# A change to a kernel

A Trainium2 kernel in raw Bass for eight cores. Each change is traced through the code before it is run; then its result is given, and at the end why.

## The inputs

The reference program's inputs, by name, type and shape, before any split over the cores:

~~~text
x: float32 [32, 100, 512]
ctx_4096: float32 [32, 1444, 512]
L0_attn_attn_qkvw: float32 [512, 1536]
L0_attn_attn_qkvb: float32 [1536]
L0_attn_attn_ow: float32 [512, 512]
L0_attn_attn_ob: float32 [512]
L0_xattn_wq: float32 [512, 512]
L0_xattn_wk: float32 [128, 512]
L0_xattn_wv: float32 [128, 512]
L0_xattn_wo: float32 [512, 512]
L0_xattn_ln_w: float32 [512]
L0_ffn_gate_wq: int32 [1792, 512]
L0_ffn_gate_scale: float32 [1792]
L0_ffn_up_wq: int32 [1792, 512]
L0_ffn_up_scale: float32 [1792]
L0_ffn_down_wq: int32 [512, 1792]
L0_ffn_down_scale: float32 [512]
~~~

## The kernel

This version passes the check below. Parts that the changes do not touch are left out, as marked.

~~~python
from contextlib import ExitStack
import concourse.bass as bass
from concourse import mybir
F32 = mybir.dt.float32
F32R = mybir.dt.float32r
I32 = mybir.dt.int32
ALU = mybir.AluOpType
ACT = mybir.ActivationFunctionType
AX = mybir.AxisListType
CORES, ALL_BATCHES = 8, 32
BATCH, SEQ, HID = ALL_BATCHES // CORES, 100, 512
TOK = BATCH * SEQ
# ... lines 13 to 16 left out
FFN = 1792
EARLY = 12
P = 128
CH = HID // P
# ... lines 21 to 33 left out
PAIRS = 2
HALVES = KV // (2 * PAIRS)
GROUPS = 2 * PAIRS
PARTS = BATCH * HALVES
COLS = 2 * REP * SEQ
FULL, REST = divmod(COLS, P)
PER_PAIR = FULL * UNITS + 1
# ... lines 41 to 44 left out
MROW_DMAS = 2 * (PAIRS + 1)
KST_DMAS = 2 * TERMS
QST_DMAS = 2 * TERMS + TERMS
def triple(nc, out, lhs, rhs):
    last = None
    for n, ((ah, al), (bh, bl)) in enumerate(zip(lhs, rhs)):
        nc.tensor.matmul(out, ah, bh, start=n == 0, stop=False)
        nc.tensor.matmul(out, ah, bl, start=False, stop=False)
        last = nc.tensor.matmul(out, al, bh, start=False, stop=n == len(lhs) - 1)
# ... lines 54 to 56 left out
        for r, kind in enumerate((0, 0, 1)):
# ... lines 58 to 62 left out
        for r, kind in enumerate((0, 1, 0)):
# ... lines 64 to 76 left out
def maximum(n):
    h, rest = divmod(n, MAXIMA)
    pair, rest = divmod(rest, PER_PAIR)
# ... lines 80 to 86 left out
        at = (UNITS - 1 - unit) * REST
# ... lines 88 to 212 left out
def encode(nc, x, xT, ctxT, wqkv, bqk, bv, wout, bout, wqT, lnw, wkvT, head_mask, stage, xT_f, bv_b, bqk_b, mask, prob, xT_h, xT_l, w_h, w_l, xb,
# ... lines 214 to 223 left out
    with ExitStack() as ctx:
        def sb(name, shape, dt):
            return ctx.enter_context(nc.sbuf_tensor("e_" + name, shape, dt))
        def sem(name):
            return ctx.enter_context(nc.semaphore("e_" + name))
# ... lines 229 to 245 left out
        oT_h = sb("oT_h", [P, CH, SEQ], F32R)
# ... lines 247 to 267 left out
        ps_x = ctx.enter_context(nc.psum_tensor("e_ps_x", [P, 2, 512], F32))
# ... lines 269 to 302 left out
        oT_high = sem("oT_high")
# ... lines 304 to 321 left out
        mhi_done = sem("mhi_done")
# ... lines 323 to 326 left out
        before = [None, None, ("keys", CH - 1), ("queries", CH - 1), ("values", BATCH - 1)]
# ... lines 328 to 341 left out
        def highs(n):
# ... lines 343 to 351 left out
        def _(sp):
# ... lines 353 to 429 left out
        def _(pe):
# ... lines 431 to 439 left out
            def features(step, slot, tokens=slice(0, TOK)):
                out, full = use(step)
                some_features(out[:, tokens], step[1], slot, tokens).then_inc(full, 1)
            def hidden(step, left, slot):
                out, full = use(step)
                triple(nc, out[0:SEQ, :], left, [(w_h[:, slot, c, :], w_l[:, slot, c, :]) for c in range(CH)]).then_inc(full, 1)
            def turn_rows(step, src):
                out, full = use(step)
# ... lines 448 to 464 left out
            def turn(step):
                _, b, n, j = step
                if j % 2 == 0:
                    pe.wait_ge(exp_done, 2 * (2 * b + n) + j // 2 + 1)
                out, full = use(step)
# ... lines 470 to 481 left out
            def tokens(step):
                _, b, n = step
                pe.wait_ge(o_read, 2 * b + n + 1)
                out, full = use(step)
# ... lines 486 to 505 left out
            def turn_values(step):
# ... lines 507 to 509 left out
                out, full = use(step)
# ... lines 511 to 516 left out
            for s in schedule:
# ... lines 518 to 548 left out
                elif step == "max":
# ... lines 550 to 552 left out
                    _, pair, tile, unit = maximum(at[0])
                    out, full = use(s)
                    scores_to_reduce(nc, out, qst0[:, pair, :], qrest0[:, pair, :], kst0[:, pair, :], tile, unit).then_inc(full, 1)
                elif step == "turn_maxima":
                    pe.wait_ge(nmax_done, 1)
                    out, full = use(s)
                    nc.tensor.transpose(out[0:PAIRS * FULL, 0:P], nmax[:, :], ident[:, :])
                    nc.tensor.transpose(out[0:PAIRS, P:P + UNITS * REST], prest[:, :], ident[0:UNITS * REST, 0:UNITS * REST]
                                        ).then_inc(full, 1)
# ... lines 562 to 568 left out
        def _(act):
            def weights(piece, *half):
# ... lines 571 to 573 left out
                for h in half or range(2):
                    n = half_of(piece, h)
                    act.wait_ge(w_in[n % 2], 16 * (n // 2 + 1))
                    nc.scalar.copy(w_h[:, slot, 2 * h:2 * h + 2, :], stage[:, n % 2, :].rearrange("p (c n) -> p c n", c=2)).then_inc(w_high, 1)
            def turn(step):
                _, b, n, j = step
# ... lines 580 to 582 left out
                nc.scalar.copy(pT[:, j % 2], tokens4(ps_x[0:SEQ, ring.bank(step), :])).then_inc(x_read[ring.bank(step)], 1)
            for s in schedule:
# ... lines 585 to 587 left out
                elif step == "inputs":
                    rows = slice(2 * at[0], 2 * at[0] + 2)
                    act.wait_ge(xT_in[at[0]], 16)
                    nc.scalar.copy(xT_h[:, rows, :], xT_f[:, rows, :]).then_inc(in_high, 1)
                elif step == "ctx_weights":
                    act.wait_ge(w_in[CTX_HALF % 2], 16 * (CTX_HALF // 2 + 1))
                    nc.scalar.copy(wkv_h[:, :, :], stage[:, CTX_HALF % 2, :].rearrange("p (c n) -> p c n", c=CH)).then_inc(w_high, 1)
                elif step == "split" and not on_pool(at[0]):
# ... lines 596 to 601 left out
                    nc.scalar.copy(cx_h[:, n % CX, 0:w], cx_f[:, n % CF, 0:w]).then_inc(act_high, 1)
                elif step == "ctx_read":
# ... lines 604 to 608 left out
                    nc.scalar.copy(kp_l[:, u % 2, 0:w], ps_k[:, 0:w]).then_inc(k_read, 1)
                    if u > 0:
                        wait_full(act, ("ctx_turned", u - 1))
                    nc.scalar.copy(vT[:, 0:w], ps_v[:, 0:w]).then_inc(vT_done, 1)
# ... lines 613 to 627 left out
                elif step == "weigh" and at[2] == QUADS - 1:
                    b, n, _ = at
# ... lines 630 to 632 left out
                    nc.scalar.copy(oT[:, n, :].rearrange("p (j q) -> p j q", j=QUADS), ps_o).then_inc(o_read, 1)
                elif step == "tokens_turned":
# ... lines 635 to 639 left out
                    nc.scalar.copy(oT_h[:, :, :], tokens4(ps_x[:, ring.bank(s), :])).then_inc(oT_high, 1)
                elif step == "norm":
# ... lines 642 to 644 left out
                    nc.scalar.activation(hn[:, :], x1[:, at[0] % 2, :], ACT.Square, scale=HID ** -0.5,
                                         accum_out=ssq[:, :]).then_inc(ssq_done, 1)
                elif step == "normed_turned":
                    wait_full(act, s)
                    nc.scalar.copy(xT_h[:, :, batch(at[0])], tokens4(ps_x[:, ring.bank(s), :])).then_inc(hT_high, 1)
# ... lines 650 to 654 left out
        def _(dve):
# ... lines 656 to 662 left out
            def softmax(b, n):
                for two in range(2):
# ... lines 665 to 669 left out
                    nc.vector.tensor_reduce(m, s, AX.X, ALU.max).then_inc(max_done, 1)
                    dve.wait_ge(max_done, i + 1)
                    if b > 0:
                        wait_full(dve, ("turn", b - 1, n, QUADS - 1))
                    nc.vector.tensor_tensor(prob[:, n, heads, :].rearrange("p (r h) k -> p r h k", r=2), s,
                                            m.unsqueeze(3).to_broadcast([SEQ, 2, 4, SEQ]), ALU.subtract).then_inc(s_read, 1)
            def turn(step):
                _, b, n, j = step
# ... lines 678 to 681 left out
            def tokens(step):
                _, b, n = step
# ... lines 684 to 693 left out
            for s in schedule:
# ... lines 695 to 714 left out
                elif step == "queries":
                    m = at[0]
                    wait_full(dve, s)
                    nc.vector.tensor_scalar(qT[:, m, :], ps_x[:, ring.bank(s), 0:TOK], bqk_b[:, m:m + 1], SCALE, ALU.add,
                                            ALU.mult).then_inc(x_read[ring.bank(s)], 1)
# ... lines 720 to 733 left out
                elif step == "tokens_turned":
                    dve.wait_ge(oT_high, at[0] + 1)
# ... lines 736 to 749 left out
                elif step == "norm":
                    b = at[0]
                    dve.wait_ge(rstd_done, b + 1)
                    nc.vector.tensor_scalar(x1[:, b % 2, :], x1[:, b % 2, :], mv[:, 0:1], rstd[:, :], ALU.subtract, ALU.mult).then_inc(x1_done, 1)
                elif step == "rms":
# ... lines 755 to 758 left out
                    nc.vector.scalar_tensor_tensor(hn[:, :], x1[:, b % 2, :], rrms[:, :], lnw_b[:, :], ALU.mult, ALU.mult).then_inc(hn_done, 1)
# ... lines 760 to 763 left out
                elif step == "early_queries":
                    m = at[0]
                    dve.wait_ge(q0_high, m + 1)
                    nc.vector.scalar_tensor_tensor(q0_l[:, m, :], ps_x[:, ring.bank(s), 0:SEQ], SCALE, q0_h[:, m, :].bitcast(F32),
                                                   ALU.mult, ALU.subtract).then_inc(x_read[ring.bank(s)], 1)
                elif step == "max":
                    n = at[0]
                    _, pair, tile, unit = maximum(n)
                    scores = ps_x[:, ring.bank(s), :]
                    wait_full(dve, s)
                    if tile < FULL:
                        nc.vector.reduce_max(pmax[:, pair, tile, unit:unit + 1], scores[:, 0:UN[unit]], AX.X).then_inc(x_read[ring.bank(s)], 1)
                    else:
                        nc.vector.reduce_max(prest[:, pair:pair + 1], scores[0:UNITS * REST, 0:UR], AX.X).then_inc(x_read[ring.bank(s)], 1)
# ... lines 778 to 782 left out
                elif step == "turn_maxima":
                    turned = ps_x[0:PAIRS * FULL, ring.bank(s), 0:P]
                    rest = ps_x[0:PAIRS, ring.bank(s), P:P + UNITS * REST].rearrange("p (u c) -> p c u", u=UNITS)
                    wait_full(dve, s)
                    nc.vector.tensor_copy(mrow_h[:, :], turned).then_inc(mhi_done, 1)
                    nc.vector.tensor_reduce(nrest[:, :], rest, AX.X, ALU.max, negate=True).then_inc(nrest_done, 1)
                    dve.wait_ge(mhi_done, 1)
                    dve.wait_ge(nrest_done, 1)
                    nc.vector.tensor_tensor(mrow_l[:, :], turned, mrow_h[:, :].bitcast(F32), ALU.subtract).then_inc(x_read[ring.bank(s)], 1)
# ... lines 792 to 795 left out
        def _(pool):
# ... lines 797 to 803 left out
            for step, *at in schedule:
                if step == "split":
# ... lines 806 to 813 left out
                    if on_pool(n):
                        pool.wait_ge(pool_high, highs(n))
                    else:
                        pool.wait_ge(act_high, highs(n))
# ... lines 818 to 835 left out
                elif step == "second_keys":
                    wait_full(pool, ("turn", BATCH - 1, 1, QUADS - 1))
                    nc.gpsimd.memset(kst1[:, :, :].bitcast(F32), 1.0).then_inc(kst1_ones, 1)
                elif step == "scores" and at[1] == 1:
# ... lines 840 to 842 left out
                    nc.gpsimd.tensor_tensor(xb[:, b % 2, :], xb[:, b % 2, :], bout_b[:, :], ALU.add).then_inc(xb_done, 1)
                elif step == "project":
                    b = at[0]
                    pool.wait_ge(mv_done, b + 1)
                    nc.gpsimd.tensor_tensor(ve[:, :], mv[:, 1:2], eps[:, :], ALU.add).then_inc(ve_done, 1)
                    pool.wait_ge(ve_done, b + 1)
                    nc.gpsimd.tensor_tensor(rstd[:, :], ve[:, :], half[:, :], ALU.pow).then_inc(rstd_done, 1)
                elif step == "norm":
                    b = at[0]
                    pool.wait_ge(ssq_done, b + 1)
                    nc.gpsimd.tensor_tensor(me[:, :], ssq[:, :], eps[:, :], ALU.add).then_inc(me_done, 1)
                    pool.wait_ge(me_done, b + 1)
                    nc.gpsimd.tensor_tensor(rrms[:, :], me[:, :], half[:, :], ALU.pow).then_inc(rrms_done, 1)
def attend(nc, vaug, kst0, kst1, qst0, qrest0, kst1_in, kst1_ones, first_mrow_in, xT_h, xT_l, wq_h, wq_l, qparts, kparts, x1_in, wo, gate_in, up_in, down_in, size_scratch, x2, x2T_h, x2T_l, gate_h, up_h, low_flag):
    with ExitStack() as ctx:
        def sb(name, shape, dt):
            return ctx.enter_context(nc.sbuf_tensor("c_" + name, shape, dt))
        def sem(name):
            return ctx.enter_context(nc.semaphore("c_" + name))
# ... lines 862 to 867 left out
        TILES = FFN // P
        PIECES = [("wo", c, None) for c in range(CH)] + [(kind, tile, src) for tile in range(TILES) for kind, src in
                                                          (("gate", gate_in), ("up", up_in), ("down", down_in))]
        STAGES = 3
        LOW_AT, FLAG_AT = 7 * KT + 4, 7 * KT + 9
        def square_at(i):
            return 8 + (i - CH) * 19 // 10
        def to_keep(i):
            kind, at, _ = PIECES[i]
            return kind == "wo" or kind != "down" and at < EARLY
        def kept(i):
            return sum(to_keep(n) for n in range(i + 1))
        LARGE = float(2 ** 23)
        MX = 3
# ... lines 882 to 885 left out
        pmax = sb("pmax", [P, 2, PAIRS, FULL, UNITS], F32)
        prest = sb("prest", [UNITS * REST, 2, PAIRS], F32)
        nmax = sb("nmax", [P, PAIRS * FULL], F32)
        nrest = sb("nrest", [PAIRS, REST], F32)
        mrow_h = sb("mrow_h", [PAIRS * FULL, P], F32R)
        mrow_l = sb("mrow_l", [PAIRS * FULL, P], F32R)
# ... lines 892 to 895 left out
        otok = sb("otok", [SEQ, HALVES, HID // HALVES], F32)
        oT_h = sb("oT_h", [P, CH, SEQ], F32R)
        oT_l = sb("oT_l", [P, CH, SEQ], F32R)
        wo_h = sb("wo_h", [P, CH, HID], F32R)
        wo_l = sb("wo_l", [P, CH, HID], F32R)
        x1 = sb("x1", [SEQ, HID], F32)
        stats = sb("stats", [SEQ, 6], F32)
        mv = sb("mv", [SEQ, 2], F32)
        ve = sb("ve", [SEQ, 1], F32)
        rstd = sb("rstd", [SEQ, 1], F32)
# ... lines 906 to 913 stand in the diff
        ident = sb("ident", [P, P], F32)
        q_h, q_l = x2T_h, x2T_l
        zeros = qrest0[0:1, :, :].rearrange("p a n -> p (a n)")
        ps_st = ctx.enter_context(nc.psum_tensor("c_ps_st", [P, PAIRS, 2, 512], F32))
        ps_mx = ctx.enter_context(nc.psum_tensor("c_ps_mx", [P, MX, 512], F32))
        ps_pv = ctx.enter_context(nc.psum_tensor("c_ps_pv", [P, 512], F32))
        zeroed = sem("zeroed")
        const_done = sem("const_done")
        q_zeroed = [sem(f"q_zeroed{b}") for b in range(QB)]
# ... lines 923 to 926 left out
        q_sent = sem("q_sent")
# ... lines 928 to 931 left out
        m_full = sem("m_full")
        mhi_done = sem("mhi_done")
# ... lines 934 to 936 left out
        mrow_in = sem("mrow_in")
# ... lines 938 to 943 left out
        oT_full = sem("oT_full")
        oT_high = sem("oT_high")
        proj_full = sem("proj_full")
        x1_in_sb = sem("x1_in")
        stats_done = sem("stats_done")
        mv_done = sem("mv_done")
        ve_done = sem("ve_done")
        rstd_done = sem("rstd_done")
        x2_done = sem("x2_done")
        x2T_full = sem("x2T_full")
        x2T_high = sem("x2T_high")
        piece_in = [sem(f"piece_in{i}") for i in range(STAGES)]
# ... lines 956 to 961 stand in the diff
        size_most_done = sem("size_most_done")
        low_flag_done = sem("low_flag_done")
        def taken_by(s):
            if s < KT - LEAD:
                return MAXIMA + AHEAD + max(0, -(-(s + 1) * (MAXIMA - AHEAD) // (KT - LEAD)))
            return min(PARTS * MAXIMA, MAXIMA + -(-(s + 1 + LEAD) * MAXIMA // KT))
        def taken(s):
            return range(taken_by(s - 1), taken_by(s))
        def maxima_of(s):
            return next((h for h in range(1, PARTS) if taken_by(s - 2) < MAXIMA * (h + 1) <= taken_by(s - 1)), None)
        def step_work(s):
            h, k = divmod(s, KT)
            now = [("max", n) for n in taken(s)]
            parts = [now[0:1], now[1:2], now[2:3], now[3:]]
            if maxima_of(s):
                parts[1] = parts[1] + [("turn", maxima_of(s))]
            if k == 1 and h > 0:
                parts[2] = [("out", h - 1)] + parts[2]
            if h % HALVES == 0 and h > 0 and k in AFTER:
                parts[2] = [(AFTER[k], h // HALVES - 1)] + parts[2]
            if s in (LOW_AT, FLAG_AT):
                parts[2] = parts[2] + [("low" if s == LOW_AT else "flag", 0)]
            return parts
        AFTER = {2: "o_turned", 4: "proj", 6: "norm", 7: "x2_turned"}
        NO_BANK = ("norm", "low", "flag")
        last = [("out", PARTS - 1)] + [(kind, BATCH - 1) for kind in AFTER.values()]
# ... lines 988 to 990 left out
        in_turn = first + [use for s in range(STEPS) for part in step_work(s) for use in part] + last
        place = {use: i for i, use in enumerate(use for use in in_turn if use[0] not in NO_BANK)}
        def loads(n, slots):
            return n // slots + (n % slots > 0)
        def load_piece(queue, i):
            kind, at, src = PIECES[i]
            if kind == "wo":
                queue.dma_start(stage[:, i % STAGES, :].bitcast(F32), wo[:, at, :]).then_inc(piece_in[i % STAGES], 16)
            else:
                queue.dma_start(stage[:, i % STAGES, :], src[at]).then_inc(piece_in[i % STAGES], 16)
        block = ctx.enter_context(nc.Block())
        @block.sync
        def _(sp):
# ... lines 1004 to 1009 left out
            def load_queries(b):
                if b == 1:
                    sp.wait_ge(q_sent, 2 * 16 * CH)
# ... lines 1013 to 1018 left out
            def load_maxima(h):
                b, part = divmod(h, HALVES)
                sp.wait_ge(mx_read, place["turn", h] + 1)
                sp.wait_ge(mrest_done, h)
                load_maxima_rows(nc.sync, qst[b % QB], part, (mrow_h, mrest_h), (mrow_l, mrest_l), mrow_in)
            def load_x1(b):
                if b > 0:
                    sp.wait_ge(mx_read, place["proj", b - 1] + 1)
                sp.dma_start(x1[:, :], x1_in[b]).then_inc(x1_in_sb, 16)
            def load_pieces(pieces):
                for i in pieces:
                    if i >= STAGES:
                        sp.wait_ge(piece_kept, i - STAGES + 1)
                    load_piece(nc.sync, i)
            def send_queries(m):
                sp.wait_ge(mx_read, place["features", m] + 1)
                for part, q in enumerate((q_h, q_l)):
                    sp.dma_start(qparts[part, 1:, m].rearrange("b p t -> p b t"),
                                 q[:, m, SEQ:TOK].bitcast(F32).rearrange("p (b t) -> p b t", t=SEQ)).then_inc(q_sent, 16)
            load_pieces(range(STAGES))
# ... lines 1039 to 1043 left out
            load_pieces(range(STAGES, STAGES + CH))
            for h in range(PARTS):
# ... lines 1046 to 1054 left out
                if h == LOW_AT // KT:
                    sp.wait_ge(size_col_done, 1)
                    sp.dma_start(size_scratch, size_col[:, :]).then_inc(size_out, 16)
# ... lines 1058 to 1060 left out
        def _(pe):
            def to_bank(use):
                i = place[use]
                if i >= MX:
                    pe.wait_ge(mx_read, i - MX + 1)
                return i % MX
            def take_maximum(n):
                h, pair, tile, unit = maximum(n)
# ... lines 1069 to 1085 left out
            def turn_maxima(h):
                pe.wait_ge(nmax_done, h)
                bank = to_bank(("turn", h))
                nc.tensor.transpose(ps_mx[0:PAIRS * FULL, bank, 0:P], nmax[:, :], ident[:, :])
                nc.tensor.transpose(ps_mx[0:PAIRS, bank, P:P + UNITS * REST], prest[:, h % 2, :],
                                    ident[0:UNITS * REST, 0:UNITS * REST]).then_inc(m_full, 1)
            def scores(s, pair):
                h, k = divmod(s, KT)
                if k == 0 and pair == 0:
                    if h == 0:
                        pe.wait_ge(first_mrow_in, 16 * MROW_DMAS)
                    else:
                        pe.wait_ge(mrow_in, 16 * MROW_DMAS * h)
                if s > 0:
                    pe.wait_ge(exp_done[pair], s)
                for group in range(2):
                    done = nc.tensor.matmul(ps_st[0:KTN[k], pair, group, 0:REP * SEQ], kst[h % SLOTS][:, pair, K0[k]:K0[k] + KTN[k]],
                                            qst[h // HALVES % QB][:, h % HALVES * PAIRS + pair, group * REP * SEQ:(group + 1) * REP * SEQ],
                                            start=True, stop=True)
                done.then_inc(st_full[pair], 1)
            def values(s):
# ... lines 1107 to 1110 left out
                for pair in range(PAIRS):
                    pe.wait_ge(exp_done[pair], s + 1)
# ... lines 1113 to 1116 left out
            def turn_outputs(h):
                pe.wait_ge(pv_read, h + 1)
                bank = to_bank(("out", h))
                for i in range(REP):
                    done = nc.tensor.transpose(ps_mx[0:SEQ, bank, i * P:(i + 1) * P], oT[:, i * SEQ:(i + 1) * SEQ], ident[:, :])
                done.then_inc(o_full, 1)
            def turn_rows(step, src, full):
                bank = to_bank(step)
                for c in range(CH):
                    done = nc.tensor.transpose(ps_mx[:, bank, c * SEQ:(c + 1) * SEQ], src[:, c * P:(c + 1) * P], ident[0:SEQ, 0:SEQ])
                done.then_inc(full, 1)
            def turn_tokens(b):
                pe.wait_ge(mx_read, place["out", HALVES * b + HALVES - 1] + 1)
                turn_rows(("o_turned", b), otok[:, :, :].rearrange("p a n -> p (a n)"), oT_full)
            def project(b):
                pe.wait_ge(mx_read, place["o_turned", b] + 1)
                if b == 0:
                    pe.wait_ge(piece_kept, CH)
                bank = to_bank(("proj", b))
                triple(nc, ps_mx[0:SEQ, bank, :], [(oT_h[:, c, :], oT_l[:, c, :]) for c in range(CH)],
                       [(wo_h[:, c, :], wo_l[:, c, :]) for c in range(CH)]).then_inc(proj_full, 1)
            def turn_normed(b):
                pe.wait_ge(x2_done, b + 1)
                turn_rows(("x2_turned", b), x2[:, b, :], x2T_full)
            def nothing(at):
                pass
            fill = {"features": features, "max": take_maximum, "turn": turn_maxima, "out": turn_outputs, "o_turned": turn_tokens, "proj": project,
                    "x2_turned": turn_normed, "norm": nothing, "low": nothing, "flag": nothing}
# ... lines 1145 to 1148 left out
            for s in range(STEPS + 1):
                parts = step_work(s) if s < STEPS else [[]] * 4
# ... lines 1151 to 1160 left out
                for kind, at in parts[3]:
                    fill[kind](at)
            for kind, at in last:
                fill[kind](at)
        @block.scalar
        def _(act):
            def read_output(h):
                act.wait_ge(pv_done, KT * (h + 1))
# ... lines 1169 to 1174 stand in the diff
                    act.wait_ge(st_full[pair], s + 1)
                    if s >= 2:
# ... lines 1177 to 1196 stand in the diff
                h, pair, tile, unit = maximum(n)
                bank = place["max", n] % MX
                dve.wait_ge(mx_full, n - MAXIMA + 1)
                if n % MAXIMA == 0 and h > 2:
                    dve.wait_ge(m_full, h - 2)
                if tile < FULL:
                    out, scores = pmax[:, h % 2, pair, tile, unit:unit + 1], ps_mx[:, bank, 0:UN[unit]]
                else:
                    out, scores = prest[:, h % 2, pair:pair + 1], ps_mx[0:UNITS * REST, bank, 0:UR]
                nc.vector.reduce_max(out, scores, AX.X).then_inc(mx_read, 1)
                if n % MAXIMA == MAXIMA - 1:
                    dve.wait_ge(mx_read, place["max", n] + 1)
                    if h > 1:
                        dve.wait_ge(m_full, h - 1)
                    nc.vector.tensor_reduce(nmax[:, :].rearrange("p (a t) -> p a t", a=PAIRS), pmax[:, h % 2], AX.X, ALU.max,
                                            negate=True).then_inc(nmax_done, 1)
            def split_features(m):
                scores = ps_mx[:, place["features", m] % MX, 0:TOK - SEQ]
                dve.wait_ge(f_full, m + 1)
                nc.vector.tensor_scalar(q_h[:, m, SEQ:TOK], scores, SCALE, None, ALU.mult).then_inc(q_high, 1)
                dve.wait_ge(q_high, m + 1)
                nc.vector.scalar_tensor_tensor(q_l[:, m, SEQ:TOK], scores, SCALE, q_h[:, m, SEQ:TOK].bitcast(F32),
                                               ALU.mult, ALU.subtract).then_inc(mx_read, 1)
            def split_maxima(h):
                bank = place["turn", h] % MX
                turned = ps_mx[0:PAIRS * FULL, bank, 0:P]
                rest = ps_mx[0:PAIRS, bank, P:P + UNITS * REST].rearrange("p (u c) -> p c u", u=UNITS)
# ... lines 1224 to 1230 stand in the diff
                nc.vector.tensor_tensor(mrow_l[:, :], turned, mrow_h[:, :].bitcast(F32), ALU.subtract).then_inc(mx_read, 1)
                nc.vector.tensor_copy(mrest_h[:, :], nrest[:, :]).then_inc(mrest_high, 1)
                dve.wait_ge(mrest_high, h)
                nc.vector.tensor_tensor(mrest_l[:, :], nrest[:, :], mrest_h[:, :].bitcast(F32), ALU.subtract).then_inc(mrest_done, 1)
            def outputs(h):
                o = ps_mx[0:SEQ, place["out", h] % MX, :].rearrange("p (i c v) -> p i c v", i=REP, c=GROUPS)
                dve.wait_ge(o_full, h + 1)
                if h > 0:
                    dve.wait_ge(mx_read, place["out", h - 1] + 1)
                nc.vector.reciprocal(rsum[:, :].rearrange("p (i c) -> p i c", i=REP), o[:, :, :, HD]).then_inc(rsum_done, 1)
                dve.wait_ge(rsum_done, h + 1)
                b, part = divmod(h, HALVES)
                if b > 0:
                    dve.wait_ge(oT_full, b)
                nc.vector.tensor_tensor(otok[:, part].rearrange("p (c i d) -> p i c d", c=GROUPS, i=REP), o[:, :, :, 0:HD],
                                        rsum[:, :].rearrange("p (i c) -> p i c", i=REP).unsqueeze(3).to_broadcast([SEQ, REP, GROUPS, HD]),
                                        ALU.mult).then_inc(mx_read, 1)
            def split_turned(step, full, high_done, high, low):
# ... lines 1249 to 1255 stand in the diff
                if b > 0:
                    dve.wait_ge(proj_full, b)
                split_turned(("o_turned", b), oT_full, oT_high, oT_h[:, :, :], oT_l[:, :, :])
            def split_normed(b):
                tokens = slice(b * SEQ, (b + 1) * SEQ)
                if b == 0:
                    dve.wait_ge(q_sent, 2 * 16 * CH)
                split_turned(("x2_turned", b), x2T_full, x2T_high, x2T_h[:, :, tokens], x2T_l[:, :, tokens])
            def residual(b):
                dve.wait_ge(proj_full, b + 1)
                dve.wait_ge(x1_in_sb, 16 * (b + 1))
                nc.vector.tensor_tensor(x2[:, b, :], ps_mx[0:SEQ, place["proj", b] % MX, :], x1[:, :], ALU.add).then_inc(mx_read, 1)
                dve.wait_ge(mx_read, place["proj", b] + 1)
                nc.vector.bn_stats(stats[:, :], x2[:, b, :]).then_inc(stats_done, 1)
                dve.wait_ge(stats_done, b + 1)
                if b > 0:
                    dve.wait_ge(x2_done, b)
                nc.vector.bn_aggr(mv[:, :], stats[:, :]).then_inc(mv_done, 1)
            def norm(b):
# ... lines 1275 to 1282 stand in the diff
                dve.wait_ge(size_most_done, 1)
                nc.vector.tensor_scalar(low_flag[:, :], size_most[:, :], LARGE, None, ALU.is_gt).then_inc(low_flag_done, 1)
            read = {"features": split_features, "max": take_maximum, "turn": split_maxima, "out": outputs, "o_turned": split_tokens, "proj": residual,
                    "norm": norm, "x2_turned": split_normed, "low": low_parts, "flag": low_parts_flag}
            for kind, at in in_turn:
                read[kind](at)
        @block.gpsimd
        def _(pool):
            identity(nc, pool, ident[:, :], zeroed).then_inc(const_done, 1)
# ... lines 1292 to 1300 left out
            def keep(i):
                kind, at, _ = PIECES[i]
                pool.wait_ge(piece_in[i % STAGES], 16 * (i // STAGES + 1))
                if kind != "wo":
                    if at == 0:
                        pool.wait_ge(f_full, CH)
                    high = gate_h if kind == "gate" else up_h
                    nc.gpsimd.tensor_copy(high[:, at, :], stage[:, i % STAGES, :]).then_inc(piece_kept, 1)
                    return
                piece = stage[:, i % STAGES, :].bitcast(F32)
# ... lines 1311 to 1316 stand in the diff
                pool.wait_ge(ve_done, b + 1)
                nc.gpsimd.tensor_tensor(rstd[:, :], ve[:, :], minus_half[:, :], ALU.pow).then_inc(rstd_done, 1)
            def before_piece(b):
                step = (b + 1) * HALVES * KT + next(k for k, kind in AFTER.items() if kind == "proj")
                return next((i for i in range(CH, len(PIECES)) if square_at(i) >= step + 4), len(PIECES))
            for i in range(len(PIECES)):
                for b in range(BATCH):
                    if before_piece(b) == i:
# ... lines 1325 to 1330 stand in the diff
def feed_forward(nc, y, down_h, x2, x2T_h, x2T_l, gate_h, up_h, low_flag, gate_in, gscale, up_in, uscale, down_in, dscale, y_out):
    with ExitStack() as ctx:
        def sb(name, shape, dt):
            return ctx.enter_context(nc.sbuf_tensor("f_" + name, shape, dt))
        def sem(name):
            return ctx.enter_context(nc.semaphore("f_" + name))
        TILES = FFN // P
        PIECES = 3
        STAGES = 4
        WEIGHTS = []
        for tile in range(TILES):
            WEIGHTS.append(("down", tile))
            late = EARLY + tile // 2
            if late < TILES:
                WEIGHTS.append((("gate", "up")[tile % 2], late))
        ready = {weight: n + 1 for n, weight in enumerate(WEIGHTS)}
        stage = sb("stage", [P, STAGES, HID], I32)
        late_h = sb("late_h", [P, 2, TILES - EARLY, HID], F32R)
        raw = sb("raw", [P, 2, PIECES, HID], I32)
        lows = sb("lows", [P, 2, PIECES, HID], F32R)
        gs = sb("gs", [P, TILES], F32)
        us = sb("us", [P, TILES], F32)
        ds = sb("ds", [SEQ, HID], F32)
# ... lines 1354 to 1368 left out
        w_in = [sem(f"w_in{i}") for i in range(STAGES)]
        w_high = sem("w_high")
        raw_in = [[sem(f"raw_in{i}_{k}") for k in range(PIECES)] for i in range(2)]
# ... lines 1372 to 1389 left out
        def high(kind, tile):
            if kind == "down":
                return down_h[:, tile, :]
            if tile >= EARLY:
                return late_h[:, ("gate", "up").index(kind), tile - EARLY, :]
            return (gate_h if kind == "gate" else up_h)[:, tile, :]
# ... lines 1396 to 1400 left out
        KINDS = ("gate", "up", "down")
# ... lines 1402 to 1406 left out
        def _(sp):
            def load_weights(n):
                kind, tile = WEIGHTS[n]
                if n >= STAGES:
                    sp.wait_ge(w_high, n - STAGES + 1)
                sp.dma_start(stage[:, n % STAGES, :], sources[kind][tile]).then_inc(w_in[n % STAGES], 16)
# ... lines 1413 to 1417 left out
            with sp.If(some_low(sp)):
                for tile in range(TILES):
                    for piece, kind in enumerate(KINDS):
                        if tile >= 2:
                            sp.wait_ge(low_done, (tile - 2) * PIECES + piece + 1)
# ... lines 1423 to 1434 left out
        def _(pe):
            def tiles(low):
                def weights(tile, piece):
                    wait_ready(pe, KINDS[piece], tile)
                    if low:
                        pe.wait_ge(low_done, tile * PIECES + piece + 1)
# ... lines 1441 to 1455 left out
                def outputs(tile):
                    w_high, w_low = weights(tile, 2)
                    pe.wait_ge(hid_split, tile + 1)
                    for b in range(BATCH):
                        tokens = slice(b * SEQ, (b + 1) * SEQ)
                        first, last = tile == 0, tile == TILES - 1
# ... lines 1462 to 1479 left out
        def _(act):
            def make_ready(n):
                act.wait_ge(w_in[n % STAGES], 16 * (n // STAGES + 1))
                nc.scalar.copy(high(*WEIGHTS[n]), stage[:, n % STAGES, :]).then_inc(w_high, 1)
# ... lines 1484 to 1492 left out
        def _(dve):
            def tiles(low):
                for tile in range(TILES):
# ... lines 1496 to 1508 left out
                    nc.vector.scalar_tensor_tensor(hid[:, i, :], ps_u[:, i, 0:TOK], us[:, tile:tile + 1], act_g[:, i, :],
                                                   ALU.mult, ALU.mult).then_inc(hid_done, 1)
# ... lines 1511 to 1521 left out
            def norm(b):
                dve.wait_ge(rstd_done, b + 1)
                nc.vector.tensor_scalar(y[:, b, :], y[:, b, :], mv[:, b, 0:1], rstd[:, b:b + 1], ALU.subtract, ALU.mult).then_inc(out_done, 1)
# ... lines 1525 to 1530 left out
            for b in range(BATCH + 2):
                if b < BATCH:
                    dve.wait_ge(y_full, b + 1)
                    nc.vector.tensor_tensor(y[:, b, :], ps_y[0:SEQ, b, :], ds[:, :], ALU.mult).then_inc(y_scaled, 1)
# ... lines 1535 to 1539 left out
        def _(pool):
# ... lines 1541 to 1543 left out
            for b in range(BATCH + 1):
                if b < BATCH:
                    pool.wait_ge(y_scaled, b + 1)
                    nc.gpsimd.tensor_tensor(y[:, b, :], y[:, b, :], x2[:, b, :], ALU.add).then_inc(y_added, 1)
                if b > 0:
                    pool.wait_ge(mv_done, b)
                    nc.gpsimd.tensor_tensor(ve[:, b - 1:b], mv[:, b - 1, 1:2], eps[:, :], ALU.add).then_inc(ve_done, 1)
                    pool.wait_ge(ve_done, b)
                    nc.gpsimd.tensor_tensor(rstd[:, b - 1:b], ve[:, b - 1:b], minus_half[:, :], ALU.pow).then_inc(rstd_done, 1)
def program(nc, x, xT, ctxT, wqkv, bqk, bv, wout, bout, wqT, lnw, wkvT, head_mask, wo, gate, gscale, up, uscale, down, dscale, y):
    def scratch(name, shape, dt):
        return nc.dram_tensor(name, shape, dt, kind="Internal").ap()
# ... lines 1556 to 1559 left out
    with ExitStack() as ctx:
        def sb(name, shape, dt):
            return ctx.enter_context(nc.sbuf_tensor(name, shape, dt))
        vaug = sb("vaug", [KTW, BATCH, KT, KV, VW], F32)
        with ExitStack() as before:
            def early(name, shape):
                return before.enter_context(nc.sbuf_tensor(name, shape, F32))
            y_sb = early("y_sb", [SEQ, BATCH, HID])
            down_h = before.enter_context(nc.sbuf_tensor("f_down_h", [P, FFN // P, HID], F32R))
        with ExitStack() as before:
            stage = early("e_stage", [P, 2, 2 * HID])
# ... lines 1571 to 1581 left out
        mrow_h = sb("mrow0_h", [PAIRS * FULL, P], F32R)
# ... lines 1583 to 1587 left out
        mrow_in = ctx.enter_context(nc.semaphore("mrow0_in"))
# ... lines 1589 to 1594 left out
        gate_h = sb("gate_h", [P, EARLY, HID], F32R)
        up_h = sb("up_h", [P, EARLY, HID], F32R)
# ... lines 1597 to 1602 left out
        x2T_h = sb("x2T_h", [P, CH, TOK], F32R)
# ... lines 1604 to 1633 left out
        "gate": a["L0_ffn_gate_wq"].reshape(tiles, P, CH, P).transpose(0, 3, 2, 1).reshape(tiles, P, HID),
        "gscale": a["L0_ffn_gate_scale"].reshape(tiles, P).T,
        "up": a["L0_ffn_up_wq"].reshape(tiles, P, CH, P).transpose(0, 3, 2, 1).reshape(tiles, P, HID),
# ... lines 1637 to 1643 left out
        for core in range(CORES):
# ... lines 1645 to 1650 left out
~~~

## The check

Each version is built for the chip and then run in the instruction-level simulator with its race detector on. The run must end, and the outputs must be finite and agree with the reference within bounds. A version can fail by a data race, a semaphore race, a deadlock, NaN or inf, wrong values, a read of memory that it has not written, or a refusal by the build. The simulator fills memory that was never written with NaN and refuses most reads of bytes that still belong to an earlier tile. The race detector takes semaphore waits and drains, with what follows from them, as order. Queue order serves between TensorE's matmuls and transposes, except in the row-tile case below; on another engine it does not order a compute instruction's write after an earlier compute instruction's read, whatever the distance. It also counts as data races, when nothing orders them, two engines on one PSUM bank and 32-partition quadrant, reads included; two matmuls from different row tiles of one tiling mode into one bank and quadrant; and two Pool instructions in which different Q7 cores both read or both write the same 16 partitions, the cores being counted from each operand's start partition. A wait on an engine's compute instruction covers its earlier compute instructions. Most reads of SBUF or PSUM bytes last written under another tensor's name are refused, padding included.

## Change 1, to the kernel above

~~~diff
--- before.py
+++ after.py
@@ -906,8 +906,7 @@
         minus_half = sb("minus_half", [SEQ, 1], F32)
         eps = sb("eps", [SEQ, 1], F32)
         stage = sb("stage", [P, STAGES, HID], I32)
-        squares = sb("squares", [P, HID], F32)
-        size = sb("size", [P, TILES * 3], F32)
+        sizes = sb("sizes", [P, HID], F32)
         size_col = sb("size_col", [P, 1], F32)
         size_row = sb("size_row", [1, P], F32)
         size_most = sb("size_most", [1, 1], F32)
@@ -956,6 +955,8 @@
         wo_high = sem("wo_high")
         piece_kept = sem("piece_kept")
         squared = sem("squared")
+        measured = sem("measured")
+        piece_cast = sem("piece_cast")
         size_col_done = sem("size_col_done")
         size_out = sem("size_out")
         size_in = sem("size_in")
@@ -1169,6 +1170,24 @@
                 if h > 0:
                     act.wait_ge(o_full, h)
                 nc.scalar.copy(oT[:, :], ps_pv[:, 0:REP * SEQ]).then_inc(pv_read, 1)
+            def maxima_high(h):
+                act.wait_ge(m_full, h)
+                if h > 1:
+                    act.wait_ge(mrow_in, 16 * MROW_DMAS * (h - 1))
+                nc.scalar.copy(mrow_h[:, :], ps_mx[0:PAIRS * FULL, place["turn", h] % MX, 0:P]).then_inc(mhi_done, 1)
+            def turned_high(step, full, high_done, high):
+                kind, b = step
+                act.wait_ge(full, b + 1)
+                nc.scalar.copy(high, ps_mx[:, place[step] % MX, 0:CH * SEQ].rearrange("p (c q) -> p c q", c=CH)).then_inc(high_done, 1)
+            def tokens_high(b):
+                if b > 0:
+                    act.wait_ge(proj_full, b)
+                turned_high(("o_turned", b), oT_full, oT_high, oT_h[:, :, :])
+            def normed_high(b):
+                if b == 0:
+                    act.wait_ge(q_sent, 2 * 16 * CH)
+                turned_high(("x2_turned", b), x2T_full, x2T_high, x2T_h[:, :, b * SEQ:(b + 1) * SEQ])
+            highs = {"o_turned": tokens_high, "x2_turned": normed_high}
             for s in range(STEPS):
                 h, k = divmod(s, KT)
                 for pair in range(PAIRS):
@@ -1177,20 +1196,22 @@
                         act.wait_ge(pv_done, s - 1)
                     nc.scalar.activation(prob[0:KTN[k], s % 2, 2 * pair:2 * pair + 2, :], ps_st[0:KTN[k], pair, :, 0:REP * SEQ],
                                          ACT.Exp).then_inc(exp_done[pair], 1)
+                    if pair == 0 and maxima_of(s):
+                        maxima_high(maxima_of(s))
                 if k == 0 and h > 0:
                     read_output(h - 1)
+                for kind, at in step_work(s)[2]:
+                    if kind in ("o_turned", "x2_turned"):
+                        highs[kind](at)
                 for i in range(CH, len(PIECES)):
                     if square_at(i) + 1 == s and i + STAGES < len(PIECES):
-                        act.wait_ge(squared, i - CH + 1)
+                        act.wait_ge(measured, i - CH + 1)
                         act.wait_ge(piece_kept, kept(i))
                         load_piece(nc.scalar, i + STAGES)
-                    if square_at(i) == s:
-                        act.wait_ge(piece_in[i % STAGES], 16 * (i // STAGES + 1))
-                        if i > CH:
-                            act.wait_ge(squared, i - CH)
-                        nc.scalar.activation(squares[:, :], stage[:, i % STAGES, :], ACT.Square, accum_out=size[:, i - CH:i - CH + 1]
-                                             ).then_inc(squared, 1)
             read_output(PARTS - 1)
+            for kind, at in last:
+                if kind in ("o_turned", "x2_turned"):
+                    highs[kind](at)
         @block.vector
         def _(dve):
             def take_maximum(n):
@@ -1224,7 +1245,6 @@
                 dve.wait_ge(m_full, h)
                 if h > 1:
                     dve.wait_ge(mrow_in, 16 * MROW_DMAS * (h - 1))
-                nc.vector.tensor_copy(mrow_h[:, :], turned).then_inc(mhi_done, 1)
                 nc.vector.tensor_reduce(nrest[:, :], rest, AX.X, ALU.max, negate=True).then_inc(nrest_done, 1)
                 dve.wait_ge(mhi_done, h)
                 dve.wait_ge(nrest_done, h)
@@ -1249,7 +1269,6 @@
                 kind, b = step
                 turned = ps_mx[:, place[step] % MX, 0:CH * SEQ].rearrange("p (c q) -> p c q", c=CH)
                 dve.wait_ge(full, b + 1)
-                nc.vector.tensor_copy(high, turned).then_inc(high_done, 1)
                 dve.wait_ge(high_done, b + 1)
                 nc.vector.tensor_tensor(low, turned, high.bitcast(F32), ALU.subtract).then_inc(mx_read, 1)
             def split_tokens(b):
@@ -1275,8 +1294,8 @@
                 dve.wait_ge(rstd_done, b + 1)
                 nc.vector.tensor_scalar(x2[:, b, :], x2[:, b, :], mv[:, 0:1], rstd[:, :], ALU.subtract, ALU.mult).then_inc(x2_done, 1)
             def low_parts(_):
-                dve.wait_ge(squared, len(PIECES) - CH)
-                nc.vector.reduce_max(size_col[:, :], size[:, :], AX.X).then_inc(size_col_done, 1)
+                dve.wait_ge(measured, len(PIECES) - CH)
+                nc.vector.reduce_max(size_col[:, :], sizes[:, :], AX.X).then_inc(size_col_done, 1)
             def low_parts_flag(_):
                 dve.wait_ge(size_in, 16)
                 nc.vector.reduce_max(size_most[:, :], size_row[:, :], AX.X).then_inc(size_most_done, 1)
@@ -1311,6 +1330,24 @@
                 nc.gpsimd.tensor_copy(wo_h[:, at, :], piece).then_inc(wo_high, 1)
                 pool.wait_ge(wo_high, at + 1)
                 nc.gpsimd.tensor_tensor(wo_l[:, at, :], piece, wo_h[:, at, :].bitcast(F32), ALU.subtract).then_inc(piece_kept, 1)
+            def measure(i):
+                kind, at, _ = PIECES[i]
+                n = i - CH
+                squares = stage[:, i % STAGES, :].bitcast(F32)
+                whole = {"gate": gate_h, "up": up_h}[kind][:, at, :].bitcast(F32) if to_keep(i) else squares
+                if to_keep(i):
+                    pool.wait_ge(piece_kept, kept(i))
+                else:
+                    pool.wait_ge(piece_in[i % STAGES], 16 * (i // STAGES + 1))
+                    nc.gpsimd.tensor_copy(whole, stage[:, i % STAGES, :]).then_inc(piece_cast, 1)
+                    pool.wait_ge(piece_cast, n + 1 - kept(i) + CH)
+                if n > 0:
+                    pool.wait_ge(measured, n)
+                nc.gpsimd.tensor_tensor(squares if n > 0 else sizes[:, :], whole, whole, ALU.mult
+                                        ).then_inc(squared if n > 0 else measured, 1)
+                if n > 0:
+                    pool.wait_ge(squared, n)
+                    nc.gpsimd.tensor_tensor(sizes[:, :], sizes[:, :], squares, ALU.add).then_inc(measured, 1)
             def deviation(b):
                 pool.wait_ge(mv_done, b + 1)
                 nc.gpsimd.tensor_tensor(ve[:, :], mv[:, 1:2], eps[:, :], ALU.add).then_inc(ve_done, 1)
@@ -1325,6 +1362,8 @@
                         deviation(b)
                 if to_keep(i):
                     keep(i)
+                if i >= CH:
+                    measure(i)
             for b in range(BATCH):
                 if before_piece(b) == len(PIECES):
                     deviation(b)
~~~

### Trace

1. Hunks in order.
   - Tensors: `squares` and `size` go, `sizes` [P, HID] F32 comes.
   - Semaphores: `measured` and `piece_cast` are added.
   - ACT: `maxima_high`, `turned_high`, `tokens_high`, `normed_high` and the `highs` table are added. They read `ps_mx`, write `mrow_h`, `oT_h`, `x2T_h`, and increment `mhi_done`, `oT_high`, `x2T_high`.
   - ACT loop: `maxima_high` runs after the pair 0 Exp, and `highs` run after `read_output`. The reload waits on `measured`, and the Square activation goes. `last` is walked at the end.
   - DVE: the `mrow_h` copy and the `high` copy go. `low_parts` waits on `measured` and reads `sizes`.
   - Pool: `measure(i)` is added, called for i >= CH.

2. Tensors. `squares` was 2048 bytes per partition and `size` 14·3·4 = 168 (TILES = 1792/128 = 14). `sizes` is 2048, so space shrinks by 168 bytes. Two semaphores are added against the 256 on the core, of which some are reserved. The running total cannot be formed here.

3. `maxima_high`, write side. For h = 1 ACT waits `m_full` >= 1 and writes `mrow_h`. For h = 2 it also waits `mrow_in` >= 16·MROW_DMAS, the DMAs of h = 1. Can this write overtake the DVE read of `mrow_h` for h = 1? `load_maxima(1)` waits `mx_read` >= place["turn", 1] + 1, which the `mrow_l` subtraction gives, before it issues those DMAs. The write therefore follows both the DVE read and the DMA reads. The first `mrow_h` read for h comes after `dve.wait_ge(mhi_done, h)`, so the bytes are written under that name first.

4. `maxima_high`, PSUM side. ACT reads `ps_mx[0:PAIRS * FULL, place["turn", h] % MX, 0:P]`. On DVE, `split_maxima(h)` after the change is: `dve.wait_ge(m_full, h)`, the `mrow_in` wait for h > 1, `tensor_reduce(nrest[:, :], rest, ...)`, then `dve.wait_ge(mhi_done, h)`. `rest` is `ps_mx[0:PAIRS, bank, P:P + UNITS * REST]` with the same `bank`. `ps_mx` is [P, 3, 512] F32, so each middle index is one 2 KiB bank. ACT covers columns 0 to 127 and DVE columns from 128 on, from the same bank. Both start at partition 0, so both touch quadrant 0.

5. Is there an order between those two reads? For h = 1, ACT waits only `m_full` >= 1, and so does DVE. The `mhi_done` wait stands below the reduction, so it orders only the later subtraction. In the other direction, `nrest_done` is waited on only by DVE among the printed lines of `split_maxima` and `maxima_high`, and `maxima_high` has no wait on DVE progress past the transposes. For h = 2 both sides gain the same `mrow_in` wait, which concerns the earlier h. For the last h the waits are alike. Before the change the copy and the reduction were both on DVE, so one engine made both reads. Now two engines may read one bank and quadrant after the same increment. The Trainium skill's PSUM page states that ScalarE-read with VectorE-read on one bank and quadrant raises PSUM_COLLISION, disjoint columns included. The check counts it as a data race. `split_maxima` and `maxima_high` are printed whole, so no hidden line sits between the waits and the reads. This suspicion stays open as a fault.

6. Is the path taken? BATCH = 4, and PARTS = BATCH·HALVES is at least 4 if HALVES is at least 1. `maxima_of(s)` searches h in 1 to PARTS − 1, and `step_work` places ("turn", h) under the same condition that ACT uses. Every such h meets the unordered pair.

7. `turned_high`. ACT waits `full` >= b + 1 and copies. DVE waits `full`, then `high_done` >= b + 1, then reads the same bank. Here DVE has no PSUM read ahead of the `high_done` wait, so the bank accesses are ordered. PE reuses the bank only after `mx_read`, incremented by the DVE subtraction, which itself follows the copy. For `tokens_high(1)`, ACT waits `proj_full` >= 1, and `project(0)` waited on the DVE subtraction of b = 0; the overwrite of `oT_h` is ordered after its DVE and PE reads. `normed_high(0)` waits `q_sent`, as `q_h` shares `x2T_h`; later b write other columns, already released by the same queue sends.

8. Deadlock in the new ACT waits? `maxima_high` sits after the pair 0 Exp of step s. PE's turn needs `nmax_done`, from maxima read by the end of step s − 1, and earlier bank uses. The highs of earlier steps are already issued in ACT's program. PE's order inside a step is in lines left out, so whether a score matmul that ACT needs stands behind a blocked bank cannot be settled; no printed line forms a cycle.

9. `measure`, first trip: i = 4, n = 0, gate tile 0. `keep(4)` writes `gate_h` and increments `piece_kept` to 5; kept(4) = 5 is waited for. `whole` is the `gate_h` view, and the product goes into `sizes`, raising `measured` to 1. So `sizes` is written before it is read. i = 5 (up, tile 0): product into `stage` slot 2, then `squared` >= 1, then the addition gives `measured` = 2. The product overwrites integers that `keep(5)` had finished reading, by its `piece_kept` wait.

10. Down pieces: i = 6, n = 2, kept(6) = 6, so the wait is `piece_cast` >= 2 + 1 − 6 + 4 = 1, which is exact. The copy converts in place, int32 to F32, element for element. For the last, i = 45, n = 41, kept = 4 + 24 = 28, the wait is 41 + 1 − 28 + 4 = 18: 14 down plus 2 late gate and 2 late up tiles. The count is exact. All operands are SBUF, legal for GpSimd.

11. Reload: ACT waits `measured` >= i − CH + 1 before loading i + STAGES. The last Pool read of a slot is the addition that increments `measured`, so reuse is covered. Pool's deviation for b is placed before a piece with square_at(i) >= step + 4, and ACT waits on that piece one step later, after the `proj` step. No cycle is formed by these waits.

12. `low_parts` waits `measured` >= 42, the final addition. A single element above 4096 squares past 2^23; for 8-bit integers 42·128² is about 688,000, below it. The flag keeps its sense.

13. Forecast. The only fault found is the pair in steps 4 and 5: ACT's copy for `mrow_h` and DVE's `tensor_reduce` of `rest`, same bank and quadrant 0, with nothing ordering them. It lacks order on every schedule and is met at the first turn of maxima in `attend`. The unseen PE order could matter for a deadlock, but nothing printed supports one. The run is expected to be stopped for a data race in PSUM.

Verdict before the run: it fails with a data race (chance of passing: 4 in 100).

### Result

The version failed with a data race.

~~~text
PsumBankConflict: PSUM bank conflict (core 0): Activation READ(c_ps_mx) and the earlier DVE READ(c_ps_mx) both use PSUM bank 6, partitions 0-31, and nothing orders them: the earlier instruction is DVE instruction #219 and engine Activation is only synchronized with DVE instructions through #216.
Prior Instruction I-5580 : DVE TensorReduce wait:S[c_m_full]>=1 out=[dt.float32@c_nrest_set:[[32, 2], [1, 32]]] in=[dt.float32@c_ps_mx_set+1152:[[1536, 2], [1, 32], [32, 3]]] op=AluOpType.max axis=AxisListType.X negate=True  update:S[c_nrest_done]++1
Current Instruction I-4769 : ACT TensorCopy wait:S[c_m_full]>=1 out=[dt.float32r@c_mrow_h_set:[[128, 12], [1, 128]]] in=[dt.float32@c_ps_mx_set+1024:[[1536, 12], [1, 128]]]  update:S[c_mhi_done]++1
~~~

## Trying a fix

Steps 4 and 5 found this: ACT's `mrow_h` copy at offset 1024 and DVE #219's `nrest` reduction at 1152 read bank 6, partitions 0-31, after the same `c_m_full` >= 1. The `mhi_done` wait must precede the reduction.

~~~diff
--- before.py
+++ after.py
@@ -1246,6 +1246,6 @@
                 if h > 1:
                     dve.wait_ge(mrow_in, 16 * MROW_DMAS * (h - 1))
+                dve.wait_ge(mhi_done, h)
                 nc.vector.tensor_reduce(nrest[:, :], rest, AX.X, ALU.max, negate=True).then_inc(nrest_done, 1)
-                dve.wait_ge(mhi_done, h)
                 dve.wait_ge(nrest_done, h)
                 nc.vector.tensor_tensor(mrow_l[:, :], turned, mrow_h[:, :].bitcast(F32), ALU.subtract).then_inc(mx_read, 1)
~~~

ACT's copy raises `mhi_done` to h, so both DVE reads of that bank now follow it, and `mx_read` still releases the bank last. `maxima_high` waits for nothing that the moved DVE wait holds back, and no count or space changes. `turned_high` already has this order. The remaining risk lies in left-out PE order around ACT's new waits and in the Pool measurements, which the first fault may have hidden; passing is likely. Chance of passing: 84 in 100.

The patched version passed the check.

The run confirms that with DVE's `mhi_done` wait above the reduction the pair is ordered, and that the left-out PE order and the Pool measurements raise no fault in the simulator; the patched version was not run on a chip. The patch cures the fault and keeps the whole change. It gives up the overlap of ACT's copy with DVE's reduction. ACT waiting for `nrest_done` >= h before its copy would also order the pair.

## Why change 1 failed

The deciding rule is in the check and on the PSUM page of the Trainium skill: two engines may not access one bank and quadrant unordered, reads of disjoint columns included. Before the change the reduction stood in the same place, protected because the copy was DVE's own.

A run of the failing version on a chip can be harmed: one increment releases both reads, and when they overlap, that page reports wrong data besides the error. This is not run on a chip.

The trace in hindsight. Step 5 decided it, building on step 4's columns and quadrant.

Step 11 is false for one piece: "The last Pool read of a slot is the addition that increments `measured`". For i = 4, n = 0, no addition exists; the multiply reads `gate_h` and increments `measured`, and the slot's last Pool read is the `tensor_copy` in `keep(4)`, covered by `act.wait_ge(piece_kept, kept(i))`. Step 11 is also too general about the deviation: `before_piece(b)` can return `len(PIECES)`, which places it after every piece, and ACT waits on `measured` only where `i + STAGES < len(PIECES)`, so for i up to 42.

Step 8 left the PE order inside a step open, and step 12 rested on assumed 8-bit weights. The patched version keeps `maxima_high` with its waits, `turned_high`, `measure` and the `measured` waits, so the pass closes step 8's question in the simulator: no deadlock arose. It also met no fault in what steps 7 and 9 to 12 trace. The trace named no second fault.

To carry over. When one of several reads of a PSUM bank moves to another engine, check every read the old engine keeps on that bank and quadrant: a handshake orders only the accesses after its wait, so a read left above the wait is unordered unless another wait orders it, and can collide even on other columns.
